# A change to a kernel

A Trainium2 kernel in raw Bass. Each change is traced through the code before it is run; then its result is given, and at the end why.

## The inputs

From the reference program:

~~~python
kernel_name = 'mk_vit_tower_cls_d1_tok_img256_0c0ded'
~~~

The reference program's inputs, by name, type and shape:

~~~text
x: float32 [16, 256, 56, 56]
cls_tok: float32 [1, 1, 256]
L0_tok_w1: float32 [768, 256]
L0_tok_b1: float32 [768]
L0_tok_w2: float32 [256, 256]
L0_tok_b2: float32 [256]
L0_tok_pos_emb: float32 [7, 7]
L0_attn_t: float32 [4]
L0_attn_w_qkv: float32 [256, 384]
L0_attn_mem_kv: float32 [2, 4, 32, 4]
L0_attn_w_out: float32 [128, 256]
L0_attn_b_out: float32 [256]
L0_attn_g_out: float32 [256]
L0_attn_g_pre: float32 [256]
L0_ffn_attention_mask: float32 [8, 1, 1, 4096]
L0_ffn_wr: float32 [256, 1]
L0_ffn_br: float32 [1]
L0_ffn_w1: float32 [256, 1024]
L0_ffn_b1: float32 [1024]
L0_ffn_w2: float32 [1024, 256]
L0_ffn_b2: float32 [256]
~~~

## The kernel

This version passes the check below. Parts that the changes do not touch are left out, as marked.

~~~python
from contextlib import ExitStack
import concourse.bass as bass
from concourse import mybir
from concourse.bass import ds
ALU = mybir.AluOpType
ACT = mybir.ActivationFunctionType
F32 = mybir.dt.float32
BF16 = mybir.dt.bfloat16
FP16 = mybir.dt.float16
I32 = mybir.dt.int32
AX = mybir.AxisListType.X
NB, C, HT, WD = 16, 256, 56, 56
WS, NH, E = 4, 8, 32
NWR = HT // WS
STEP = WS * WD
NTOK = HT * WD + 1
BLK = 32
NJ = STEP // BLK
TT = STEP // 2
KC = C // 128
NS = NB * NWR
HID, NMEM = 128, 4
# ... lines 23 to 26 left out
NSEL = NB * KK
NPAIR = (NSEL + 255) // 256
SLOTS = NPAIR * 2
SEG = 400
LASTROW = NTOK - 7 * SEG
EPS = 1e-5
# ... lines 33 to 35 left out
QSC = float(E ** -0.5)
OUTLAG = 4 + NWR
RING = 20
CR = 4
def link(eng, ins, sem, value):
    ins.then_inc(sem, 1)
    eng.wait_ge(sem, value)
def pool_waits(nc, dot, n):
    nc.gpsimd.tensor_tensor(dot[:, n:n + 1], dot[:, 0:1], dot[:, 0:1], ALU.add)
# ... lines 45 to 74 stand in the diff
    out, x2d, wd, clsd = A["out"], A["x2d"], A["wd"], A["clsd"]
    with ExitStack() as ctx:
        def sb(name, shape, dt=F32):
            return ctx.enter_context(nc.sbuf_tensor(name, shape, dt))
        bank = [ctx.enter_context(nc.psum_tensor(f"bank{n}", [128, 512], F32)) for n in range(8)]
        P_QV, P_K, P_SC, P_PV, P_W2, P_T, P_LIN, P_LK = bank
        w1T = sb("w1T", [128, KC, 6, 128]); b1c = sb("b1c", [128, 6])
        w2T = sb("w2T", [128, KC, C]); b2r = sb("b2r", [128, C])
        tbl = sb("tbl", [128, 2, STEP]); posr = sb("posr", [128, STEP])
        ident = sb("ident", [128, 128])
# ... lines 85 to 93 stand in the diff
        smx = sb("smx", [128, 2 * NJ]); ssm = sb("ssm", [128, 2 * NJ]); srec = sb("srec", [128, 2 * NJ])
        pT = sb("pT", [128, 2, 2 * NJ, BLK])
# ... lines 96 to 98 left out
        mhalf = sb("mhalf", [TT, 4])
# ... lines 100 to 102 left out
        qraw = sb("qraw", [TT, 8, 32]); qmx = sb("qmx", [TT, 8]); qsh = sb("qsh", [TT, 8, 32])
        qex = sb("qex", [TT, 8, 32]); qsm = sb("qsm", [TT, 8]); qrc = sb("qrc", [TT, 8]); qs = sb("qs", [TT, 8, 32])
# ... lines 105 to 111 stand in the diff
        h2 = sb("h2", [TT, 2, C]); bst2 = sb("bst2", [TT, 2, 6]); mv2 = sb("mv2", [TT, 2, 2]); r2 = sb("r2", [TT, 2])
        x2 = sb("x2", [TT, 2, 2, C]); bs = sb("bs", [TT, 2, 2, C]); wj = sb("wj", [TT, 2, C])
        ws0 = sb("ws0", [TT, 2]); wsv = sb("wsv", [TT, 2, 2])
        clsq = sb("clsq", [128, 1]); clso = sb("clso", [1, 2, C]); pdot = sb("pdot", [1, 8]); vdot = sb("vdot", [1, 4])
# ... lines 116 to 127 stand in the diff
        x_ld, st_d = (S["x_ld0"], S["x_ld1"]), (S["st_d0"], S["st_d1"])
        def stored(eng, e, s):
            eng.wait_ge(st_d[e], (s - e) * 24 + 48)
        def credit(eng, who):
            for n in steps[who]:
                eng.sem_inc(S[n], CR)
# ... lines 134 to 161 left out
        def group(ap):
            return ap[:].rearrange("p (g o) -> p g o", o=1).broadcast_to([ap.shape[0], ap.shape[1], 32])
# ... lines 164 to 186 left out
        with nc.Block() as block:
            @block.sync
            def _(sp):
                for dst, name in loads:
                    sp.dma_start(dst[:], A[name]).then_inc(S["w_ld"], 16)
                sp.dma_start(kcst[:, 1:1 + NMEM], A["memk"]).then_inc(S["w_ld"], 16)
                sp.dma_start(vst[1:1 + NMEM, 2 * NWR, :], A["memv"]).then_inc(S["w_ld"], 16)
                sp.dma_start(wd, A["wpad"]).then_inc(S["w_ld"], 16)
                sp.wait_ge(S["w_ld"], W_ALL)
            @block.vector
            def _(dve):
                dve.wait_ge(S["w_ld"], W_ALL)
                n = [0]
                def lnk(ins, k=None):
# ... lines 201 to 208 stand in the diff
                    lnk(nc.vector.tensor_copy(hh[:, 0, t, :], clsr[:]))
                layer_norm_1(hh[:, 0], 0, lnk, lambda name: (S["ini"], 1), lambda: dve.wait_ge(S["set_g"], 5),
# ... lines 211 to 213 left out
                dve.wait_ge(S["set_p"], 1)
                nc.vector.tensor_copy(xnT[:].rearrange("p k t -> p (k t)"), P_T[:, 0:KC * STEP]).then_inc(S["ini"], 1)
                dve.wait_ge(S["set_p"], 2)
# ... lines 217 to 225 left out
                nc.vector.tensor_tensor(qs[:], qex[:], group(qrc), ALU.mult).then_inc(S["ini"], 1)
                dve.wait_ge(S["set_p"], 3)
# ... lines 228 to 230 left out
            def _(act):
                act.wait_ge(S["ini"], 5)
                nc.scalar.activation(qex[:], qsh[:], ACT.Exp).then_inc(S["set_a"], 1)
                credit(act, "scalar")
# ... lines 235 to 240 stand in the diff
                lin_qv(pe)
                lin_k(pe).then_inc(S["set_p"], 1)
                pe.wait_ge(S["ini"], 6)
                transpose_q(pe).then_inc(S["set_p"], 1)
# ... lines 245 to 247 left out
            def _(pool):
                nc.gpsimd.memset(qblk[:], 0.0).then_inc(S["set_g"], 1)
                nc.gpsimd.memset(vblk[:], 0.0).then_inc(S["set_g"], 1)
                nc.gpsimd.memset(pdot[:], 0.0).then_inc(S["set_g"], 1)
                nc.gpsimd.memset(mhalf[:], -0.5).then_inc(S["set_g"], 1)
                pool.wait_ge(S["set_g"], 4)
                pool.wait_ge(S["ini"], 1)
                nc.gpsimd.tensor_tensor(pwo[:], pwi[:], mhalf[:], ALU.pow).then_inc(S["set_g"], 1)
                credit(pool, "gpsimd")
        with nc.Block() as block:
            @block.sync
            def _(sp):
                for e in range(2):
# ... lines 261 to 267 stand in the diff
                            .then_inc(x_ld[1 - e], 16)
# ... lines 269 to 278 stand in the diff
                        at(sp, "x2_d", s)
# ... lines 280 to 286 stand in the diff
                for e in range(2):
                    sp.wait_ge(st_d[e], 48 + 24 * NS)
                sp.wait_ge(S["cls_st"], 16 * NB)
# ... lines 290 to 354 stand in the diff
                def body(F, b, i, e, on):
                    if "mix" in on:
# ... lines 357 to 359 left out
                        for m in range(2):
                            ins = nc.scalar.activation(
                                oT[:, m, :].rearrange("p (r w c) -> p r w c", r=WS, c=WS),
                                P_PV[:, m * STEP:(m + 1) * STEP].rearrange("p (w r c) -> p r w c", r=WS, c=WS), ACT.Copy)
# ... lines 364 to 385 stand in the diff
                            .then_inc(S["ctx_e"], 1)
                    if "lin" in on:
                        s = F - 3
                        at(act, "tx_ps", s)
# ... lines 390 to 402 stand in the diff
                        for t in range(2):
                            ins = nc.scalar.activation(s1[:, ds(ring(F, 2, 2 * C) + t * C, C)], hh[:, e, t, :],
                                                       ACT.Identity, bias=nmr[:, e, t:t + 1], scale=asc[:, e, t:t + 1])
# ... lines 406 to 415 stand in the diff
                        for g in range(8):
                            act.wait_ge(S["ctx_t"], b * 8 - 8 + g + 1)
                            act.wait_ge(S["ctx_ps"], b * 8 - 8 + g + 1)
                            src = P_LK if g % 2 else P_K
# ... lines 420 to 424 left out
                        nc.scalar.activation(kT[:, NTOK - 1:KCOL], kcst[:], ACT.Copy).then_inc(S["kc_d"], 1)
                    if "lin" in on:
# ... lines 427 to 429 left out
                        nc.scalar.activation(qraw[:].rearrange("p (t g) d -> p t (g d)", t=2), p_lin3[:, :, 0:128],
                                             ACT.Copy).then_inc(S["q_cp"], 1)
                        i3 = i - 3 if not isinstance(i, int) or i >= 3 else i - 3 + NWR
                        nc.scalar.activation(vst[:, ds(i3 * 2, 2), :], p_lin3[:, :, 128:256], ACT.Copy)\
                            .then_inc(S["v_cp"], 1)
                        at(act, "lk_ps", s)
                        nc.scalar.activation(kT[:, ds(i3 * STEP, STEP)], P_LK[:, 0:STEP], ACT.Copy)\
                            .then_inc(S["k_cp"], 1)
                    if "tq" in on:
                        s = F - 4
# ... lines 440 to 450 stand in the diff
                def project(e, f, P, name):
# ... lines 452 to 457 left out
                def body(F, b, i, e, on):
                    if "attn" in on:
# ... lines 460 to 468 left out
                        ins.then_inc(S["sc_ps"], 1)
                    if "mix" in on:
# ... lines 471 to 474 left out
                        for n in range(2 * NJ):
                            ins = nc.tensor.matmul(P_PV[:, n * BLK:(n + 1) * BLK],
                                                   vblk[:, e, n, :, :].rearrange("p h q -> p (h q)"),
                                                   pT[:, e, n, :], start=True, stop=True)
# ... lines 479 to 489 stand in the diff
                        at(pe, "o_t", s)
# ... lines 491 to 496 left out
                    if "lin" in on:
                        s = F - 3
                        at(pe, "xn_d", s)
# ... lines 500 to 513 stand in the diff
                        for t in range(2):
                            ins = nc.tensor.matmul(P_K[0:TT, t * C:(t + 1) * C], qc[:, e, t * TT:(t + 1) * TT], Mw[:],
                                                   start=True, stop=True)
                        ins.then_inc(S["o2_ps"], 1)
                    if "ctx" in on:
                        pe.wait_ge(S["ctx_e"], b)
# ... lines 520 to 526 stand in the diff
                            if g >= 2:
                                pe.wait_ge(S["ctx_n"], b * 8 - 8 + g - 1)
                            P = P_LK if g % 2 else P_K
                            if g < 7:
                                for q in range(4):
                                    c0 = (4 * g + q) * TT
                                    ins = nc.tensor.transpose(P[0:TT, q * 128:(q + 1) * 128], kT[:, c0:c0 + TT], ident[:])
                            else:
                                ins = nc.tensor.transpose(P[0:1 + NMEM, 0:128], kT[:, NTOK - 1:KCOL], ident[:])
                            ins.then_inc(S["ctx_t"], 1)
# ... lines 537 to 565 left out
                    if "tq" in on:
# ... lines 567 to 569 left out
                        transpose_q(pe).then_inc(S["tq_ps"], 1)
                schedule(pe, body)
            @block.vector
            def _(dve):
                def body(F, b, i, e, on):
                    if "ctx" in on:
                        at(dve, "k_cp", F - 4)
# ... lines 577 to 583 stand in the diff
                        last_row = isinstance(i, int) and i == 0
# ... lines 585 to 590 left out
                        ins.then_inc(S["sm_a"], 1)
                        at(dve, "sm_a", s)
# ... lines 593 to 598 stand in the diff
                        at(dve, "s1_d", s - 2)
# ... lines 600 to 602 left out
                        ins.then_inc(S["h_a"], 1)
# ... lines 604 to 687 stand in the diff
            @block.sync
            def _(sp):
                sp.dma_start(ob[0:G, 0, :], clsd).then_inc(S["fin_ld"], 16)
                sp.wait_ge(S["fin_d"], 8)
                sp.dma_start(out[:, 0, :], bs[0:G, 0, 0, :]).then_inc(S["fin_st"], 16)
                sp.dma_start(x2d[:, 0, :], x2[0:G, 0, 0, :]).then_inc(S["fin_st"], 16)
                sp.dma_start(wd[:, 0:1], wsv[0:G, 0, 0:1], allow_slow_non_contiguous=True)\
                    .then_inc(S["fin_st"], 16)
                sp.wait_ge(S["fin_st"], 48)
# ... lines 697 to 699 left out
                nc.gpsimd.tensor_tensor(ors[0:G, 0:1], onr[0:G, 0:1], mhalf[0:G, 0:1], ALU.pow).then_inc(S["fin_p"], 1)
                pool.wait_ge(S["fin_d"], 7)
                nc.gpsimd.tensor_tensor(r2[0:G, 0:1], v2[0:G, 0:1], mhalf[0:G, 0:1], ALU.pow).then_inc(S["fin_p"], 1)
            @block.scalar
            def _(act):
                act.wait_ge(S["fin_d"], 1)
                nc.scalar.activation(osq[0:G, 0, :], ob[0:G, 1, :], ACT.Square, scale=float(C) ** -0.5,
                                     accum_out=oss[0:G, 0:1]).then_inc(S["fin_a"], 1)
            @block.vector
            def _(dve):
                n = [0]
                def lnk(ins):
# ... lines 712 to 718 stand in the diff
                lnk(nc.vector.scalar_tensor_tensor(out=ou[0:G, 0, :], in0=ob[0:G, 1, :], scalar=ors[0:G, 0:1],
# ... lines 720 to 724 left out
                dve.wait_ge(S["fin_p"], 2)
                nc.vector.tensor_scalar(x2[0:G, 0, 0, :], h2[0:G, 0, :], mv2[0:G, 0, 0:1], r2[0:G, 0:1],
                                        ALU.subtract, ALU.mult).then_inc(S["fin_x"], 1)
# ... lines 728 to 734 left out
def select_program(nc, A, ctx):
    wd = A["wd"]
    def sb(name, shape, dt=F32):
        return ctx.enter_context(nc.sbuf_tensor(name, shape, dt))
    ids = sb("ids", [128, SLOTS], I32)
    with ExitStack() as tmp:
        def tb(name, shape, dt=F32):
            return tmp.enter_context(nc.sbuf_tensor(name, shape, dt))
# ... lines 743 to 757 left out
        S = {n: tmp.enter_context(nc.semaphore("sel_" + n)) for n in "ld c cn cp n r rd pr prd l0 l mm lst".split()}
# ... lines 759 to 761 left out
        with nc.Block() as block:
# ... lines 763 to 771 left out
                def lnk(ins, v):
                    link(dve, ins, S["c"], v)
# ... lines 774 to 827 left out
            def _(pe):
# ... lines 829 to 839 left out
                def add(q, v, start, stop):
# ... lines 841 to 852 left out
def feed_forward_program(nc, A, ids):
    with ExitStack() as ctx:
        def sb(name, shape, dt=F32):
            return ctx.enter_context(nc.sbuf_tensor(name, shape, dt))
# ... lines 857 to 865 left out
        S = {n: ctx.enter_context(nc.semaphore("ff_" + n)) for n in
             "dot ld ix g0 g1 xt xc h0 h1 h2 h3 e y ya ym wc w s0 s1".split()}
# ... lines 868 to 879 left out
        with nc.Block() as block:
# ... lines 881 to 933 left out
            def _(pe):
                def turn(p, e):
                    pe.wait_ge(g[e], (p - e) * 16 + 32)
                    pe.wait_ge(S["xc"], p + 2)
                    for t in range(2):
                        for k in range(KC):
                            ins = nc.tensor.transpose(P_X[:, k * 256 + t * 128:k * 256 + (t + 1) * 128],
                                                      xg[:, e, t, k * 128:(k + 1) * 128], idn[:])
                    ins.then_inc(S["xt"], 1)
                def up(p, e):
                    pe.wait_ge(S["xc"], p + 3)
                    for n in range(4):
                        pe.wait_ge(S["e"], (p + 1) * 4 + n + 1)
                        for m in range(2):
                            for k in range(KC):
                                hb = 2 * n + m
                                ins = nc.tensor.matmul(P_H[n][:, m * 256:(m + 1) * 256], w1[:, k, hb * 128:(hb + 1) * 128],
                                                       xgT[:, e, k, :], start=(k == 0), stop=(k == KC - 1))
                        ins.then_inc(S[f"h{n}"], 1)
                def down(p, e):
                    pe.wait_ge(S["ya"], p + 1)
                    pe.wait_ge(S["e"], (p + 2) * 4 + 4)
                    for t in range(2):
                        for hb in range(NHB):
                            ins = nc.tensor.matmul(P_Y[e][:, t * C:(t + 1) * C], hT[:, e, hb, t * 128:(t + 1) * 128],
                                                   w2[:, hb, :], start=(hb == 0), stop=(hb == NHB - 1))
                    ins.then_inc(S["y"], 1)
# ... lines 961 to 963 left out
                turn(0, 0)
# ... lines 965 to 976 stand in the diff
                act.wait_ge(S["ld"], 16 * len(loads))
                act.sem_inc(S["e"], 8)
                def body(p, e, last):
                    act.wait_ge(S["y"], p + 1)
                    for n in range(4):
                        act.wait_ge(S[f"h{n}"], p + 1)
                        for m in range(2):
                            hb = 2 * n + m
                            ins = nc.scalar.activation(hT[:, e, hb, :], P_H[n][:, m * 256:(m + 1) * 256],
                                                       ACT.Gelu_apprx_tanh, bias=b1[:, hb:hb + 1])
                        ins.then_inc(S["e"], 1)
                pairs(act, body)
            @block.vector
            def _(dve):
                dve.wait_ge(S["ld"], 16 * len(loads))
                dve.sem_inc(S["xc"], 2)
# ... lines 993 to 1002 stand in the diff
                        ins = nc.vector.tensor_tensor_reduce(wsj[:, t, :], xg[:, e, t, :], wr[:], 1.0, 0.0, ALU.mult,
                                                             ALU.add, wg[:, t:t + 1])
                    ins.then_inc(S["w"], 1)
                    dve.wait_ge(S["w"], p + 3)
                    nc.vector.tensor_scalar(wgb[:, e, :], wg[:], br[:, 0:1], None, ALU.add).then_inc(S["wc"], 1)
                def second(p, e, last):
                    dve.wait_ge(S["y"], p + 3)
                    nc.vector.tensor_tensor(yb[:, e], P_Y[e][:].rearrange("p (t c) -> p t c", t=2),
                                            b2[:].rearrange("p (o c) -> p o c", o=1).broadcast_to([128, 2, C]), ALU.add)\
                        .then_inc(S["ya"], 1)
                    dve.wait_ge(S["ya"], p + 3)
                    dve.wait_ge(S["wc"], p + 3)
                    dve.wait_ge(st[e], (p - e) * 16 + 0) if not isinstance(p, int) or p >= 2 else None
# ... lines 1016 to 1028 stand in the diff
    f = {n: np.asarray(a) for n, a in inputs.items()}
    x = np.concatenate([f["x"][:, :, WS // 2:], f["x"][:, :, :WS // 2]], axis=2)
# ... lines 1031 to 1097 left out
~~~

## The check

Each version is built for the chip and then run in the instruction-level simulator with its race detector on. The run must end, and the outputs must be finite and agree with the reference within bounds. A version can fail by a data race, a semaphore race, a deadlock, NaN or inf, wrong values, a read of memory that it has not written, or a refusal by the build. The simulator fills memory that was never written with NaN and refuses most reads of bytes that still belong to an earlier tile.

## Change 1, to the kernel above

~~~diff
--- before.py
+++ after.py
@@ -45,30 +45,38 @@
 def schedule(eng, body):
     stages = ("proj", "attn", "mix", "lin", "tq")
     every = set(stages)
+    def ctx(i):
+        return {"ctx"} if i == 3 else set()
     for f in range(6):
         body(f, 0, f, f % 2, {n for lag, n in enumerate(stages) if f >= lag})
     with eng.Fori(6, NWR - 1, 2) as i:
         body(i, 0, i, 0, every)
         body(i + 1, 0, i + 1, 1, every)
-    for i in range(4):
-        body(NWR + i, 1, i, i % 2, every | ({"ctx"} if i == 3 else set()))
-    with eng.Fori(1, NB - 1) as b:
+    for i in range(6):
+        body(NWR + i, 1, i, i % 2, every | {n for n, k in (("out", 4), ("fin", 5)) if i >= k} | ctx(i))
+    every = every | {"out", "fin"}
+    with eng.Fori(6, NWR - 1, 2) as i:
+        body(i + NWR, 1, i, 0, every)
+        body(i + (NWR + 1), 1, i + 1, 1, every)
+    for i in range(6):
+        body(2 * NWR + i, 2, i, i % 2, every | ctx(i))
+    with eng.Fori(2, NB - 1) as b:
         base = eng.snap(b * NWR)
-        with eng.Fori(4, NWR - 1, 2) as i:
+        with eng.Fori(6, NWR - 1, 2) as i:
             F = eng.snap(base + i)
-            body(F, b, i, 0, every | {"out"})
-            body(F + 1, b, i + 1, 1, every | {"out"})
-        for i in range(4):
-            body(base + NWR + i, b + 1, i, i % 2, every | {"out"} | ({"ctx"} if i == 3 else set()))
-    with eng.Fori(4, NWR - 1, 2) as i:
-        body(i + (NS - NWR), NB - 1, i, 0, every | {"out"})
-        body(i + (NS - NWR + 1), NB - 1, i + 1, 1, every | {"out"})
-    for i in range(4):
-        on = {n for lag, n in enumerate(stages) if i < lag}
-        body(NS + i, NB, i, i % 2, on | {"out"} | ({"ctx"} if i == 3 else set()))
-    with eng.Fori(4, 3 + NWR, 2) as i:
-        body(i + NS, NB, i, 0, {"out"})
-        body(i + (NS + 1), NB, i + 1, 1, {"out"})
+            body(F, b, i, 0, every)
+            body(F + 1, b, i + 1, 1, every)
+        for i in range(6):
+            body(base + NWR + i, b + 1, i, i % 2, every | ctx(i))
+    with eng.Fori(6, NWR - 1, 2) as i:
+        body(i + (NS - NWR), NB - 1, i, 0, every)
+        body(i + (NS - NWR + 1), NB - 1, i + 1, 1, every)
+    for i in range(6):
+        body(NS + i, NB, i, i % 2, {n for lag, n in enumerate(stages) if i < lag} | {"out", "fin"} | ctx(i))
+    with eng.Fori(6, 3 + NWR, 2) as i:
+        body(i + NS, NB, i, 0, {"out", "fin"})
+        body(i + (NS + 1), NB, i + 1, 1, {"out", "fin"})
+    body(NS + 4 + NWR, NB, 4 + NWR, 0, {"fin"})
 def ring(F, lag, size):
     return ((F - lag) % RING) * size
 def attention_program(nc, A):
@@ -85,9 +93,9 @@
         gpre = sb("gpre", [128, KC]); wlin = sb("wlin", [128, KC, 3 * HID])
         wout = sb("wout", [128, C]); hmask = sb("hmask", [128, 128])
         bor = sb("bor", [128, C]); gor = sb("gor", [128, C]); wrr = sb("wrr", [128, C]); brr = sb("brr", [128, 1])
+        bvr = sb("bvr", [128, 2, TT])
         xw = sb("xw", [128, 2, KC, STEP])
-        qlin = sb("qlin", [128, 2, STEP]); klin = sb("klin", [128, 2, 2, STEP])
-        vlin = sb("vlin", [128, 2, STEP]); vtr = sb("vtr", [128, 2, STEP])
+        klin = sb("klin", [128, 2, 2, STEP])
         qblk = sb("qblk", [128, 2, 2 * NJ, 4, BLK]); vblk = sb("vblk", [128, 2, 2 * NJ, 4, BLK])
         sc = sb("sc", [128, 2 * NJ, BLK]); scs = sb("scs", [128, 2 * NJ, BLK])
         pr = sb("pr", [128, 2 * NJ, BLK]); prn = sb("prn", [128, 2 * NJ, BLK])
@@ -105,7 +113,7 @@
         kT = sb("kT", [128, KCOL]); kcst = sb("kcst", [128, 1 + NMEM])
         vst = sb("vst", [TT, 2 * NWR + 1, HID]); kN = sb("kN", [TT, 2, 4 * 128])
         kmx = sb("kmx", [128, 1]); nkmx = sb("nkmx", [128, 1]); ksum = sb("ksum", [128, 1]); krc = sb("krc", [128, 1])
-        ctxT = sb("ctxT", [128, 128]); Mw = sb("Mw", [128, C])
+        ctxT = sb("ctxT", [128, 128]); Mw = sb("Mw", [128, C]); Mq = sb("Mq", [128, C]); boq = sb("boq", [128, C])
         qc = sb("qc", [128, 2, STEP])
         ob = sb("ob", [TT, 2, C]); osq = sb("osq", [TT, 2, C]); oss = sb("oss", [TT, 2])
         onr = sb("onr", [TT, 2]); ors = sb("ors", [TT, 2]); v2 = sb("v2", [TT, 2]); ou = sb("ou", [TT, 2, C])
@@ -116,12 +124,12 @@
         clss = sb("clss", [TT, C]); clsr = sb("clsr", [TT, C])
         S = {}
         steps = dict(tensor="q_ps k_ps v_ps sc_ps pv_ps w2_ps tx_ps lin_ps lk_ps tq_ps o2_ps".split(),
-                     scalar="q_lin k_lin v_lin sm_e o_t xnt q_cp v_cp k_cp qm_e q_t o2_q s1_d".split(),
-                     vector="v_tr sm_a sm_s sm_p sm_t h_a ln_v v2_d ln_s xn_d qm_s qm_d o2_a u_d x2_d w_dn".split(),
-                     gpsimd="ln_p or_p r2_p qb vb qc_d h2_d bs_d".split())
+                     scalar="qb k_lin sm_e o_t xnt q_cp v_cp k_cp qm_e q_t o2_q s1_d".split(),
+                     vector="vb sm_a sm_s sm_p sm_t h_a ln_v v2_d ln_s xn_d qm_s qm_d u_d x2_d w_dn".split(),
+                     gpsimd="ln_p or_p r2_p qc_d h2_d bs_d".split())
         for n in sum(steps.values(), []) + ("or_c x_ld0 x_ld1 w_ld ini sm_c ln_c qm_c o2_c st_d0 st_d1 ctx_m ctx_e ctx_t "
                                             "ctx_n ctx_ps ctx_c ctx_x ctx_mp ctx_mw cls_ps cls_c cls_st kc_d "
-                                            "set_d set_p set_a set_g tbl_d fin_x fin_p fin_ld fin_d fin_a fin_st").split():
+                                            "bv_d bv_p set_d set_p set_a set_g tbl_d fin_x fin_p fin_ld fin_d fin_a fin_st").split():
             S[n] = ctx.enter_context(nc.semaphore(n))
         def at(eng, name, s):
             eng.wait_ge(S[name], s + (1 + CR))
@@ -201,8 +209,14 @@
                     n[0] += 1
                     link(dve, ins, S["set_d"], n[0])
                 lnk(nc.vector.memset(vdot[:], 0.0))
+                for m in range(2):
+                    ins = nc.vector.tensor_copy(bvr[:, m, :], b1c[:, 4 + m:5 + m].broadcast_to([128, TT]))
+                ins.then_inc(S["bv_d"], 1)
+                dve.wait_ge(S["bv_p"], 1)
+                lnk(nc.vector.tensor_tensor(b2r[0:TT], b2r[0:TT], P_W2[0:TT, 0:C], ALU.add))
                 for v in range(2):
                     nc.vector.tensor_tensor(tbl[:, v, :], tbl[:, v, :], posr[:], ALU.add).then_inc(S["tbl_d"], 1)
+                lnk(nc.vector.tensor_scalar(boq[:], bor[:], 1.0 / (HID // 32), None, ALU.mult))
                 for k in range(KC):
                     lnk(nc.vector.tensor_scalar(wlin[:, k, :], wlin[:, k, :], gpre[:, k:k + 1], None, ALU.mult))
                 for t in range(2):
@@ -235,6 +249,10 @@
             @block.tensor
             def _(pe):
                 pe.wait_ge(S["w_ld"], W_ALL)
+                pe.wait_ge(S["bv_d"], 1)
+                for m in range(2):
+                    ins = nc.tensor.matmul(P_W2[0:TT, 0:C], bvr[:, m, :], w2T[:, m, :], start=(m == 0), stop=(m == 1))
+                ins.then_inc(S["bv_p"], 1)
                 pe.wait_ge(S["ini"], 3)
                 transpose_xn(pe).then_inc(S["set_p"], 1)
                 pe.wait_ge(S["ini"], 4)
@@ -261,7 +279,14 @@
                     sp.sem_inc(st_d[e], 48)
                 sp.dma_start(xw[:, 0], A["xw"][0]).then_inc(x_ld[0], 16)
                 o3, x3, w1d = A["out_rows"], x2d.rearrange("b n c -> (b n) c"), wd.rearrange("b n -> (b n)")
+                def value(n):
+                    return n if isinstance(n, int) else sp.snap(n)
                 def body(F, b, i, e, on):
+                    if "fin" in on:
+                        s = F - OUTLAG - 1
+                        bo = b - 1 if not isinstance(i, int) or i > OUTLAG - NWR else b - 2
+                        r0 = value(s * STEP + bo + 1)
+                        w0 = value(s * STEP + bo * (8 * SEG - NWR * STEP) + 1)
                     if "proj" in on:
                         at(sp, "v_ps", F - 1)
                         sp.dma_start(xw[:, 1 - e:2 - e], A["xw"][ds(F + 1, 1)].rearrange("s p k t -> p s k t"))\
@@ -269,10 +294,8 @@
                     if "ctx" in on:
                         sp.wait_ge(S["cls_c"], b)
                         sp.dma_start(clsd[ds(b - 1, 1), :], clso[0:1, 0, :]).then_inc(S["cls_st"], 16)
-                    if "out" in on:
-                        s = F - OUTLAG
-                        bo = b - 1 if not isinstance(i, int) or i >= 4 else b - 2
-                        r0 = s * STEP + bo + 1
+                    if "fin" in on:
+                        e = 1 - e
                         at(sp, "bs_d", s)
                         sp.dma_start(o3[ds(r0, STEP), :].rearrange("(t p) c -> p t c", p=TT), bs[:, e])\
                             .then_inc(st_d[e], 16)
@@ -280,7 +303,7 @@
                         sp.dma_start(x3[ds(r0, STEP), :].rearrange("(t p) c -> p t c", p=TT), x2[:, e])\
                             .then_inc(st_d[e], 16)
                         at(sp, "w_dn", s)
-                        sp.dma_start(w1d[ds(s * STEP + bo * (8 * SEG - NWR * STEP) + 1, STEP)]
+                        sp.dma_start(w1d[ds(w0, STEP)]
                                      .rearrange("(t p) -> p t", p=TT), wsv[:, e, :],
                                      allow_slow_non_contiguous=True).then_inc(st_d[e], 16)
                 schedule(sp, body)
@@ -290,65 +313,39 @@
                 sp.wait_ge(x_ld[0], 8 * NS + 16)
             @block.gpsimd
             def _(pool):
-                def blocks(dst, src, dot):
-                    pool_waits(nc, pdot, dot)
-                    for h in range(4):
-                        r = slice(32 * h, 32 * h + 32)
-                        ins = nc.gpsimd.tensor_copy(dst[r, :, h, :], src[r].rearrange("p m (j q) -> p (m j) q", q=BLK))
-                    return ins
                 def body(F, b, i, e, on):
                     if "out" in on:
                         s = F - OUTLAG
-                        if "proj" in on:
-                            at(pool, "vb", F - 1)
                         at(pool, "q_t", s)
                         at(pool, "o2_ps", s - 2)
-                        pool_waits(nc, pdot, 2)
+                        pool_waits(nc, pdot, 1)
                         nc.gpsimd.tensor_copy(qc[:, e, :], qTs[:, ds(ring(F, OUTLAG, STEP), STEP)])\
                             .then_inc(S["qc_d"], 1)
-                    if "proj" in on:
-                        at(pool, "q_lin", F)
-                        at(pool, "sc_ps", F - 2)
-                        if "out" in on:
-                            at(pool, "qc_d", F - OUTLAG)
-                            at(pool, "bs_d", F - OUTLAG - 1)
-                        else:
-                            at(pool, "vb", F - 1)
-                        blocks(qblk[:, e], qlin, 1).then_inc(S["qb"], 1)
+                    if "fin" in on:
+                        at(pool, "v2_d", F - OUTLAG - 1)
+                        nc.gpsimd.tensor_tensor(r2[:], v2[:], mhalf[:, 0:2], ALU.pow).then_inc(S["r2_p"], 1)
                     if "mix" in on:
-                        s = F - 2
-                        at(pool, "ln_v", s)
-                        if "proj" in on:
-                            at(pool, "qb", F)
+                        at(pool, "ln_v", F - 2)
                         nc.gpsimd.tensor_tensor(pwo[:], pwi[:], mhalf[:], ALU.pow).then_inc(S["ln_p"], 1)
-                    if "proj" in on:
-                        at(pool, "v_tr", F)
-                        at(pool, "pv_ps", F - 2)
-                        if "mix" in on:
-                            at(pool, "ln_p", F - 2)
-                        else:
-                            at(pool, "qb", F)
-                        blocks(vblk[:, e], vtr, 4).then_inc(S["vb"], 1)
+                    if "fin" in on:
+                        s = F - OUTLAG - 1
+                        at(pool, "x2_d", s)
+                        at(pool, "h2_d", s)
+                        stored(pool, 1 - e, s)
+                        nc.gpsimd.tensor_tensor(bs[:, 1 - e], h2[:], x2[:, 1 - e], ALU.add).then_inc(S["bs_d"], 1)
                     if "out" in on:
                         s = F - OUTLAG
-                        if "proj" in on:
-                            at(pool, "vb", F)
                         at(pool, "o2_q", s)
-                        pool_waits(nc, pdot, 3)
+                        pool_waits(nc, pdot, 2)
                         nc.gpsimd.tensor_scalar(onr[:], oss[:], TINY2, None, ALU.max).then_inc(S["or_c"], 1)
                         pool.wait_ge(S["or_c"], s + 1)
                         nc.gpsimd.tensor_tensor(ors[:], onr[:], mhalf[:, 0:2], ALU.pow).then_inc(S["or_p"], 1)
                         at(pool, "u_d", s)
                         at(pool, "s1_d", s)
                         at(pool, "x2_d", s - 1)
+                        at(pool, "bs_d", s - 1)
                         nc.gpsimd.tensor_tensor(h2[:].rearrange("p t c -> p (t c)"), ou[:].rearrange("p t c -> p (t c)"),
                                                 s1[:, ds(ring(F, OUTLAG, 2 * C), 2 * C)], ALU.add).then_inc(S["h2_d"], 1)
-                        at(pool, "v2_d", s)
-                        nc.gpsimd.tensor_tensor(r2[:], v2[:], mhalf[:, 0:2], ALU.pow).then_inc(S["r2_p"], 1)
-                        at(pool, "x2_d", s)
-                        at(pool, "h2_d", s)
-                        stored(pool, e, s)
-                        nc.gpsimd.tensor_tensor(bs[:, e], h2[:], x2[:, e], ALU.add).then_inc(S["bs_d"], 1)
                 schedule(pool, body)
             @block.scalar
             def _(act):
@@ -364,22 +361,32 @@
                         ins.then_inc(S["o_t"], 1)
                     if "proj" in on:
                         at(act, "q_ps", F)
-                        at(act, "qb", F - 1)
-                        for m in range(2):
-                            ins = nc.scalar.activation(qlin[:, m, :], P_QV[:, m * STEP:(m + 1) * STEP], ACT.Identity,
-                                                       bias=b1c[:, m:m + 1])
-                        ins.then_inc(S["q_lin"], 1)
+                        at(act, "sc_ps", F - 2)
+                        for h in range(4):
+                            r = slice(32 * h, 32 * h + 32)
+                            for m in range(2):
+                                ins = nc.scalar.activation(
+                                    qblk[r, e, m * NJ:(m + 1) * NJ, h, :],
+                                    P_QV[r, m * STEP:(m + 1) * STEP].rearrange("p (j q) -> p j q", q=BLK),
+                                    ACT.Identity, bias=b1c[r, m:m + 1])
+                        ins.then_inc(S["qb"], 1)
+                    if "attn" in on:
+                        s = F - 1
+                        at(act, "sm_s", s)
+                        at(act, "sm_p", s - 1)
+                        nc.scalar.activation(pr[:], scs[:], ACT.Exp).then_inc(S["sm_e"], 1)
+                    if "tq" in on:
+                        s = F - 4
+                        at(act, "qm_s", s)
+                        at(act, "qm_d", s - 1)
+                        nc.scalar.activation(qex[:], qsh[:], ACT.Exp).then_inc(S["qm_e"], 1)
+                    if "proj" in on:
                         at(act, "k_ps", F)
                         at(act, "sc_ps", F - 2)
                         for m in range(2):
                             ins = nc.scalar.activation(klin[:, e, m, :], P_K[:, m * STEP:(m + 1) * STEP], ACT.Identity,
                                                        bias=b1c[:, 2 + m:3 + m])
                         ins.then_inc(S["k_lin"], 1)
-                    if "attn" in on:
-                        s = F - 1
-                        at(act, "sm_s", s)
-                        at(act, "sm_p", s - 1)
-                        nc.scalar.activation(pr[:], scs[:], ACT.Exp).then_inc(S["sm_e"], 1)
                     if "ctx" in on:
                         act.wait_ge(S["ctx_m"], b)
                         nc.scalar.activation(kT[:], kT[:], ACT.Exp, bias=nkmx[:, 0:1], accum_out=ksum[:, 0:1])\
@@ -390,13 +397,6 @@
                         at(act, "lk_ps", s - 1)
                         nc.scalar.activation(xnT[:].rearrange("p k t -> p (k t)"), P_T[:, 0:KC * STEP], ACT.Copy)\
                             .then_inc(S["xnt"], 1)
-                    if "proj" in on:
-                        at(act, "v_ps", F)
-                        at(act, "v_tr", F - 1)
-                        for m in range(2):
-                            ins = nc.scalar.activation(vlin[:, m, :], P_QV[:, m * STEP:(m + 1) * STEP], ACT.Identity,
-                                                       bias=b1c[:, 4 + m:5 + m])
-                        ins.then_inc(S["v_lin"], 1)
                     if "mix" in on:
                         s = F - 2
                         at(act, "ln_s", s)
@@ -406,10 +406,10 @@
                         ins.then_inc(S["s1_d"], 1)
                     if "out" in on:
                         s = F - OUTLAG
-                        at(act, "o2_a", s)
+                        at(act, "o2_ps", s)
                         at(act, "u_d", s - 1)
                         for t in range(2):
-                            ins = nc.scalar.activation(osq[:, t, :], ob[:, t, :], ACT.Square, scale=float(C) ** -0.5,
+                            ins = nc.scalar.activation(osq[:, t, :], P_K[0:TT, t * C:(t + 1) * C], ACT.Square, scale=float(C) ** -0.5,
                                                        accum_out=oss[:, t:t + 1])
                         ins.then_inc(S["o2_q"], 1)
                     if "ctx" in on:
@@ -440,11 +440,6 @@
                         at(act, "tq_ps", s)
                         nc.scalar.activation(qTs[:, ds(ring(F, 4, STEP), STEP)], P_T[:, 0:STEP], ACT.Copy)\
                             .then_inc(S["q_t"], 1)
-                    if "lin" in on:
-                        s = F - 3
-                        at(act, "qm_s", s)
-                        at(act, "qm_d", s - 1)
-                        nc.scalar.activation(qex[:], qsh[:], ACT.Exp).then_inc(S["qm_e"], 1)
                 schedule(act, body)
             @block.tensor
             def _(pe):
@@ -479,11 +474,11 @@
                         ins.then_inc(S["pv_ps"], 1)
                     if "proj" in on:
                         pe.wait_ge(x_ld[e], (F - e) * 8 + 16)
-                        at(pe, "v_lin", F - 1)
+                        at(pe, "vb", F - 1)
                         project(e, 0, P_QV, "q_ps")
                         at(pe, "k_lin", F - 1)
                         if "out" in on:
-                            at(pe, "o2_a", F - OUTLAG - 1)
+                            at(pe, "u_d", F - OUTLAG - 1)
                         project(e, 2, P_K, "k_ps")
                     if "mix" in on:
                         s = F - 2
@@ -500,14 +495,14 @@
                         at(pe, "q_t", s - 2)
                         transpose_xn(pe).then_inc(S["tx_ps"], 1)
                     if "proj" in on:
-                        at(pe, "q_lin", F)
+                        at(pe, "qb", F)
                         project(e, 4, P_QV, "v_ps")
                     if "out" in on:
                         s = F - OUTLAG
                         at(pe, "qc_d", s)
                         bo = b - 1 if not isinstance(i, int) or i >= 4 else b - 2
                         pe.wait_ge(S["ctx_mw"], bo + 1)
-                        at(pe, "o2_a", s - 1)
+                        at(pe, "u_d", s - 1)
                         if "proj" in on:
                             at(pe, "k_lin", F)
                         pe.wait_ge(S["ctx_n"], (bo + 1) * 8)
@@ -520,7 +515,7 @@
                         at(pe, "k_cp", F - 4)
                         at(pe, "k_lin", F) if "proj" in on else None
                         if "out" in on:
-                            at(pe, "o2_a", F - OUTLAG)
+                            at(pe, "u_d", F - OUTLAG)
                         at(pe, "q_cp", F - 4)
                         at(pe, "v_cp", F - 4)
                         def turn(g):
@@ -577,7 +572,7 @@
                         if not isinstance(b, int) or b > 1:
                             dve.wait_ge(S["kc_d"], b - 1)
                             dve.wait_ge(S["ctx_e"], b - 1)
-                        link(dve, nc.vector.tensor_reduce(kmx[:], kT[:], AX, ALU.max), S["ctx_c"], b * 2 - 1)
+                        link(dve, nc.vector.tensor_reduce(kmx[:], kT[:], AX, ALU.max), S["ctx_c"], b * 3 - 2)
                         nc.vector.tensor_scalar(nkmx[:], kmx[:], -1.0, None, ALU.mult).then_inc(S["ctx_m"], 1)
                     if "attn" in on:
                         s, p = F - 1, 1 - e
@@ -593,6 +588,35 @@
                         link(dve, nc.vector.tensor_reduce(smx[:], sc[:], AX, ALU.max), S["sm_c"], s * 3 + 1)
                         at(dve, "sm_e", s - 1)
                         nc.vector.tensor_tensor(scs[:], sc[:], group(smx), ALU.subtract).then_inc(S["sm_s"], 1)
+                    if "tq" in on:
+                        s = F - 4
+                        at(dve, "qm_e", s)
+                        link(dve, nc.vector.tensor_reduce(qsm[:], qex[:], AX, ALU.add), S["qm_c"], s * 3 + 2)
+                        link(dve, nc.vector.reciprocal(qrc[:], qsm[:]), S["qm_c"], s * 3 + 3)
+                        at(dve, "tq_ps", s - 1)
+                        nc.vector.tensor_tensor(qs[:], qex[:], group(qrc), ALU.mult).then_inc(S["qm_d"], 1)
+                    if "fin" in on:
+                        s = F - OUTLAG - 1
+                        at(dve, "h2_d", s)
+                        for t in range(2):
+                            ins = nc.vector.bn_stats(bst2[:, t, :], h2[:, t, :])
+                        link(dve, ins, S["o2_c"], s * 3 + 1)
+                        nc.vector.tensor_copy(vdot[:, 2:3], vdot[:, 0:1])
+                        for t in range(2):
+                            ins = nc.vector.bn_aggr(mv2[:, t, :], bst2[:, t, :])
+                        link(dve, ins, S["o2_c"], s * 3 + 2)
+                        nc.vector.tensor_scalar(v2[:], mv2[:, :, 1], EPS, None, ALU.add).then_inc(S["v2_d"], 1)
+                    if "attn" in on:
+                        s, p = F - 1, 1 - e
+                        at(dve, "sm_e", s)
+                        link(dve, nc.vector.tensor_reduce(ssm[:], pr[:], AX, ALU.add), S["sm_c"], s * 3 + 2)
+                        link(dve, nc.vector.reciprocal(srec[:], ssm[:]), S["sm_c"], s * 3 + 3)
+                        nc.vector.tensor_tensor(prn[:], pr[:], group(srec), ALU.mult).then_inc(S["sm_p"], 1)
+                    if "attn" in on:
+                        at(dve, "sm_p", s)
+                        at(dve, "pv_ps", s - 2)
+                        nc.vector.transpose(pT[:, p].rearrange("p n q -> p (n q)"),
+                                            prn[:].rearrange("p n q -> p (n q)")).then_inc(S["sm_t"], 1)
                     if "mix" in on:
                         s = F - 2
                         at(dve, "w2_ps", s)
@@ -604,84 +628,60 @@
                         at(dve, "h_a", s)
                         layer_norm_1(hh[:, e], e, lambda ins, k: link(dve, ins, S["ln_c"], s * 5 + k),
                                      lambda name: (S[name], 1), lambda: at(dve, "ln_p", s), lambda: at(dve, "tx_ps", s - 1))
-                    if "attn" in on:
-                        s, p = F - 1, 1 - e
-                        at(dve, "sm_e", s)
-                        link(dve, nc.vector.tensor_reduce(ssm[:], pr[:], AX, ALU.add), S["sm_c"], s * 3 + 2)
-                        link(dve, nc.vector.reciprocal(srec[:], ssm[:]), S["sm_c"], s * 3 + 3)
-                        nc.vector.tensor_tensor(prn[:], pr[:], group(srec), ALU.mult).then_inc(S["sm_p"], 1)
-                    if "attn" in on:
-                        at(dve, "sm_p", s)
-                        at(dve, "pv_ps", s - 2)
-                        nc.vector.transpose(pT[:, p].rearrange("p n q -> p (n q)"),
-                                            prn[:].rearrange("p n q -> p (n q)")).then_inc(S["sm_t"], 1)
-                    if "proj" in on:
-                        at(dve, "v_lin", F)
-                        at(dve, "vb", F - 1)
-                        nc.vector.transpose(vtr[:].rearrange("p m q -> p (m q)"),
-                                            vlin[:].rearrange("p m q -> p (m q)")).then_inc(S["v_tr"], 1)
-                    if "out" in on:
-                        s = F - OUTLAG
-                        at(dve, "o2_ps", s)
-                        at(dve, "o2_q", s - 1)
-                        nc.vector.tensor_tensor(
-                            ob[:], P_K[0:TT, :].rearrange("p (t c) -> p t c", t=2),
-                            bor[0:TT, :].rearrange("p (o c) -> p o c", o=1).broadcast_to([TT, 2, C]), ALU.add)\
-                            .then_inc(S["o2_a"], 1)
-                        at(dve, "or_p", s)
-                        at(dve, "h2_d", s - 1)
-                        for t in range(2):
-                            ins = nc.vector.scalar_tensor_tensor(out=ou[:, t, :], in0=ob[:, t, :], scalar=ors[:, t:t + 1],
-                                                                 in1=gor[0:TT, :], op0=ALU.mult, op1=ALU.mult)
-                        ins.then_inc(S["u_d"], 1)
-                        at(dve, "h2_d", s)
-                        for t in range(2):
-                            ins = nc.vector.bn_stats(bst2[:, t, :], h2[:, t, :])
-                        link(dve, ins, S["o2_c"], s * 3 + 1)
-                        nc.vector.tensor_copy(vdot[:, 2:3], vdot[:, 0:1])
-                        for t in range(2):
-                            ins = nc.vector.bn_aggr(mv2[:, t, :], bst2[:, t, :])
-                        link(dve, ins, S["o2_c"], s * 3 + 2)
-                        nc.vector.tensor_scalar(v2[:], mv2[:, :, 1], EPS, None, ALU.add).then_inc(S["v2_d"], 1)
+                    if "fin" in on:
+                        s, o = F - OUTLAG - 1, 1 - e
                         at(dve, "r2_p", s)
                         at(dve, "bs_d", s - 2)
-                        stored(dve, e, s)
+                        stored(dve, o, s)
                         for t in range(2):
-                            ins = nc.vector.tensor_scalar(x2[:, e, t, :], h2[:, t, :], mv2[:, t, 0:1], r2[:, t:t + 1],
+                            ins = nc.vector.tensor_scalar(x2[:, o, t, :], h2[:, t, :], mv2[:, t, 0:1], r2[:, t:t + 1],
                                                           ALU.subtract, ALU.mult)
                         ins.then_inc(S["x2_d"], 1)
                         at(dve, "x2_d", s)
                         for t in range(2):
-                            ins = nc.vector.tensor_tensor_reduce(wj[:, t, :], x2[:, e, t, :], wrr[0:TT, :], 1.0, 0.0, ALU.mult,
+                            ins = nc.vector.tensor_tensor_reduce(wj[:, t, :], x2[:, o, t, :], wrr[0:TT, :], 1.0, 0.0, ALU.mult,
                                                                  ALU.add, ws0[:, t:t + 1])
                         link(dve, ins, S["o2_c"], s * 3 + 3)
-                        nc.vector.tensor_scalar(wsv[:, e, :], ws0[:], brr[0:TT, 0:1], None, ALU.add).then_inc(S["w_dn"], 1)
+                        nc.vector.tensor_scalar(wsv[:, o, :], ws0[:], brr[0:TT, 0:1], None, ALU.add).then_inc(S["w_dn"], 1)
+                    if "proj" in on:
+                        at(dve, "v_ps", F)
+                        at(dve, "pv_ps", F - 2)
+                        for h in range(4):
+                            r = slice(32 * h, 32 * h + 32)
+                            ins = nc.vector.transpose(vblk[r, e, :, h, :],
+                                                      P_QV[r, 0:2 * STEP].rearrange("p (n q) -> p n q", q=BLK))
+                        ins.then_inc(S["vb"], 1)
                     if "ctx" in on:
                         dve.wait_ge(S["ctx_e"], b)
                         if not isinstance(b, int) or b > 1:
                             dve.wait_ge(S["ctx_mw"], b - 1)
-                        link(dve, nc.vector.reciprocal(krc[:], ksum[:]), S["ctx_c"], b * 2)
+                        link(dve, nc.vector.reciprocal(krc[:], ksum[:]), S["ctx_c"], b * 3 - 1)
                         dve.wait_ge(S["ctx_ps"], b * 8 + 2)
                         nc.vector.tensor_tensor(ctxT[:], P_LIN[:, 0:128], hmask[:], ALU.mult).then_inc(S["ctx_x"], 1)
                         dve.wait_ge(S["ctx_mp"], b)
                         if "out" in on:
                             at(dve, "o2_ps", F - OUTLAG)
-                        nc.vector.tensor_scalar(Mw[:], P_LIN[:, 256:512], krc[:, 0:1], QSC, ALU.mult, ALU.mult).then_inc(S["ctx_mw"], 1)
+                        link(dve, nc.vector.tensor_scalar(Mq[:], P_LIN[:, 256:512], krc[:, 0:1], QSC, ALU.mult, ALU.mult),
+                             S["ctx_c"], b * 3)
+                        nc.vector.tensor_tensor(Mw[:], Mq[:], boq[:], ALU.add).then_inc(S["ctx_mw"], 1)
                         dve.wait_ge(S["cls_ps"], b)
                         if not isinstance(b, int) or b > 1:
                             dve.wait_ge(S["cls_st"], b * 16 - 16)
                         nc.vector.tensor_copy(clso[0:1, 0, :], P_LIN[0:1, 0:C]).then_inc(S["cls_c"], 1)
+                    if "out" in on:
+                        s = F - OUTLAG
+                        at(dve, "or_p", s)
+                        at(dve, "h2_d", s - 1)
+                        for t in range(2):
+                            ins = nc.vector.scalar_tensor_tensor(out=ou[:, t, :], in0=P_K[0:TT, t * C:(t + 1) * C], scalar=ors[:, t:t + 1],
+                                                                 in1=gor[0:TT, :], op0=ALU.mult, op1=ALU.mult)
+                        ins.then_inc(S["u_d"], 1)
                     if "lin" in on:
                         s = F - 3
                         at(dve, "q_cp", s)
                         link(dve, nc.vector.tensor_reduce(qmx[:], qraw[:], AX, ALU.max), S["qm_c"], s * 3 + 1)
                         at(dve, "qm_e", s - 1)
                         nc.vector.tensor_tensor(qsh[:], qraw[:], group(qmx), ALU.subtract).then_inc(S["qm_s"], 1)
-                        at(dve, "qm_e", s)
-                        link(dve, nc.vector.tensor_reduce(qsm[:], qex[:], AX, ALU.add), S["qm_c"], s * 3 + 2)
-                        link(dve, nc.vector.reciprocal(qrc[:], qsm[:]), S["qm_c"], s * 3 + 3)
-                        at(dve, "tq_ps", s - 1)
-                        nc.vector.tensor_tensor(qs[:], qex[:], group(qrc), ALU.mult).then_inc(S["qm_d"], 1)
                 schedule(dve, body)
         G = NB
         with nc.Block() as block:
@@ -712,7 +712,7 @@
                     n[0] += 1
                     link(dve, ins, S["fin_d"], n[0])
                 dve.wait_ge(S["fin_ld"], 16)
-                lnk(nc.vector.tensor_tensor(ob[0:G, 1, :], ob[0:G, 0, :], bor[0:G], ALU.add))
+                lnk(nc.vector.tensor_copy(ob[0:G, 1, :], ob[0:G, 0, :]))
                 dve.wait_ge(S["fin_a"], 1)
                 lnk(nc.vector.tensor_scalar(onr[0:G, 0:1], oss[0:G, 0:1], TINY2, None, ALU.max))
                 dve.wait_ge(S["fin_p"], 1)
@@ -965,12 +965,18 @@
                 up(0, 0)
                 turn(1, 1)
                 up(1, 1)
+                turn(2, 0)
                 down(0, 0)
-                with pe.Fori(2, NPAIR - 1, 2) as p:
+                with pe.Fori(2, NPAIR - 3, 2) as p:
                     for e in range(2):
-                        turn(p + e, e)
                         up(p + e, e)
+                        turn(p + e + 1, 1 - e)
                         down(p + e - 1, 1 - e)
+                up(NPAIR - 2, 0)
+                turn(NPAIR - 1, 1)
+                down(NPAIR - 3, 1)
+                up(NPAIR - 1, 1)
+                down(NPAIR - 2, 0)
                 down(NPAIR - 1, 1)
             @block.scalar
             def _(act):
@@ -993,10 +999,11 @@
                 dve.sem_inc(S["ya"], 2)
                 dve.sem_inc(S["w"], 2)
                 dve.sem_inc(S["wc"], 2)
-                def first(p, e, last):
+                def turned(p, e):
                     dve.wait_ge(S["xt"], p + 3)
                     dve.wait_ge(S["h3"], p - 1) if not isinstance(p, int) or p >= 2 else None
                     nc.vector.tensor_copy(xgT[:, e].rearrange("p k t -> p (k t)"), P_X[:]).then_inc(S["xc"], 1)
+                def weigh(p, e):
                     dve.wait_ge(g[e], (p - e) * 16 + 32)
                     dve.wait_ge(S["wc"], p + 2)
                     for t in range(2):
@@ -1016,13 +1023,22 @@
                     for t in range(2):
                         ins = nc.vector.tensor_scalar(ym[:, e, t, :], yb[:, e, t, :], wgb[:, e, t:t + 1], None, ALU.mult)
                     ins.then_inc(S["ym"], 1)
-                first(0, 0, False)
-                first(1, 1, False)
+                turned(0, 0)
+                weigh(0, 0)
+                turned(1, 1)
+                weigh(1, 1)
+                turned(2, 0)
                 second(0, 0, False)
-                with dve.Fori(2, NPAIR - 1, 2) as p:
+                weigh(2, 0)
+                with dve.Fori(2, NPAIR - 3, 2) as p:
                     for e in range(2):
-                        first(p + e, e, False)
+                        turned(p + e + 1, 1 - e)
                         second(p + e - 1, 1 - e, False)
+                        weigh(p + e + 1, 1 - e)
+                turned(NPAIR - 1, 1)
+                second(NPAIR - 3, 1, False)
+                weigh(NPAIR - 1, 1)
+                second(NPAIR - 2, 0, False)
                 second(NPAIR - 1, 1, True)
 def lay_out(inputs):
     import numpy as np
~~~

### Trace

1. Hunks in order.
- `schedule`: six-step unrolled heads, new stage "fin" one step after "out", ctx still at i == 3, a trailing `body(NS + 4 + NWR, ...)`.
- Buffers: `bvr`, `Mq`, `boq` added; `qlin`, `vlin`, `vtr` dropped.
- Semaphores: `qb` moves to scalar, `vb` to vector; `q_lin`, `v_lin`, `v_tr`, `o2_a` go; `bv_d`, `bv_p` come.
- Set-up: v bias folded into `b2r` through P_W2; `boq` = `bor`/4.
- SP: stores move to "fin", buffer `1 - e`, offsets snapped.
- Pool: block copies removed; r2, bs move to "fin".
- ACT: writes `qblk` from P_QV; Exp of q moves to "tq"; Square reads P_K.
- PE: waits renamed `vb`, `qb`, `u_d`.
- DVE: reordered; transposes P_QV into `vblk`; `Mq` then `Mw`; `ou` reads P_K; "out" now follows "ctx".
- Final block: `bor` add becomes a copy.
- Feed-forward: turn of the next pair pulled forward.

2. Schedule counts. NWR = 14, OUTLAG = 18, NS = 224. The old `Fori(4, NWR - 1, 2)` covered 4 to 13 with an exclusive end, so `Fori(6, 13, 2)` gives 6, 8, 10, 12. "out" starts at F = 18 (b 1, i 4, s 0) and "fin" at F = 19 (i 5, s 0). In the tail, `Fori(6, 17, 2)` reaches F = NS + 17: out s = 223, fin s = 222; the extra body at NS + 18 does fin s = 223. Every step is done once.

3. Parity and rows of "fin". s = F - 19 has the opposite parity to F, matching `1 - e`. `i > OUTLAG - NWR` means i >= 5 gives bo = b - 1; F = 14b + 5 gives s = 14(b - 1), image b - 1. At i = 4, s = 14(b - 1) - 1, image b - 2. Both are right. The store count is 48 + 24(s - e) before step s on a buffer, and 48 + 24·224 at the end, agreeing with the final wait.

4. Is the bias folding exact? Attention rows sum to 1, so v bias contributes bv·W2, which `bvr` times `w2T` over two halves puts into each of 112 rows. The q softmax sums to 1 in each of four groups, so adding `boq` = bor/4 to every row of `Mw` yields bor. `Mq` is linked through `ctx_c` = 3b before `Mw` reads it, and the three links per b are 3b-2, 3b-1, 3b. The class row now takes the copy, since its bias would come through `Mw`; the line that makes that row is not printed.

5. Set-up handshake. DVE increments `bv_d` on its second copy and waits `bv_p`; PE's first waits are `w_ld` and `bv_d`. No cycle. The main pipeline uses P_W2 only after that block.

6. P_QV turnover. PE writes q after `at(pe, "vb", F - 1)`; ACT reads after `q_ps` F; PE writes v after `qb` F; DVE reads after `v_ps` F. One reader or writer at a time. `qblk[e]` is guarded by `sc_ps` F - 2, `vblk[e]` by `pv_ps` F - 2. The zeros outside the diagonal blocks stay from the Pool memsets.

7. Operands. ACT writes 32-partition slices of `qblk` from P_QV at the same quadrant, with a matching bias slice. The DVE transpose takes a PSUM fp32 input and a strided SBUF output of 14 blocks of 32×32 in 32 partitions. The Trainium skill describes DVE's transpose as working on 32×32 blocks; it does not say whether a three-dimensional pattern is taken. That stays a small doubt about the build. Space shrinks: 5376 bytes per partition go, 2944 come.

8. P_K with both ACT and DVE reading. The Trainium skill counts two engines reading one bank and quadrant as a PSUM collision. Here Square increments `o2_q`, Pool then produces `or_p`, and DVE's `ou` waits `or_p`, so the reads are serial. The next k projection waits `u_d` F - OUTLAG - 1, which covers the last read.

9. Is `u_d` available everywhere PE now waits for it? It was `o2_a`, early in DVE's old "out" block, which stood before DVE's second "ctx" block. Now "out" stands after it. PE in "ctx" has, before `def turn(g)`: `if "out" in on: at(pe, "u_d", F - OUTLAG)`. That is the current step's value, not the preceding one.

10. Run b = 1: F = 17, "out" is absent, so PE does not wait on `u_d`. The turns run, `ctx_ps` advances, and DVE finishes ctx.

11. Run b = 2, i = 3: F = 31, `every` contains "out". PE issues o2 for s = 13 (its waits need `u_d` 12, present), then in ctx waits `u_d` >= 13 + 5 = 18. DVE's increments through F = 30 cover s = 0 to 12: 13, plus credit 4, gives 17. The eighteenth is DVE's "out" at F = 31.

12. DVE at F = 31 reaches "ctx" first: `dve.wait_ge(S["ctx_e"], b)` can be met, since ACT needs only `ctx_m` there. Then comes `dve.wait_ge(S["ctx_ps"], b * 8 + 2)`, which is 18. ACT's wait `b * 8 - 8 + g + 1` at b = 1, g = 0 needs 1 before copying the first turned group, so the semaphore must be seeded; a seed of 2 and eight groups fit 8b + 2. After b = 1 it stands at 10. The remaining eight come from PE's context groups, which consume copies of turns made behind the `u_d` wait.

13. Can anything else release it? `u_d` is incremented only in DVE's "out". ACT's copies wait `ctx_t`, which comes from PE's turns. Pool can finish `or_p` 13, but DVE does not arrive to use it. DVE also waits `ctx_mp` and `cls_ps` later in the same block. PE holds for DVE and DVE holds for PE: a closed cycle on in-order streams, independent of timing.

14. Feed-forward, briefly. `turn(2, 0)` needs `xc` >= 4, met by seed 2 plus two copies; `turned(2, 0)` needs `h3` >= 1, from `up(0, 0)`. The gather's waits are not printed. This block runs after the attention program in any case.

15. Weighing. Arithmetic, bank order and stage counts hold in the printed lines. The transpose pattern is a slight risk at build. The cycle at F = 31 between PE's `u_d` wait and DVE's `ctx_ps` wait occurs on every schedule, before later stages matter. The forecast is a deadlock in the second image's context step.

Verdict before the run: it deadlocks (chance of passing: 4 in 100).

### Result

The version deadlocked.

~~~text
DeadlockException: Deadlock detected!
simulate(): machine quiescent with 6 timeline(s) still parked — deadlock:
  Core 0: DVE waits for PE, PE waits for DVE.
  The program has branches, so an instruction said to be still to come may never run.
  Core 0: DVE is stuck at I-8633 (TensorTensor, kernel.py:660): ctx_ps (Sem159) is 10 and must be >= 18. PE I-5585 (Matmult, kernel.py:536) would add 1, but comes 12 instructions after I-5572, where PE is stuck; 23 more instructions would add to it.
  Core 0: PE is stuck at I-5572 (EventSemaphore, just before kernel.py:528): u_d (Sem135) is 17 and must be >= 18. DVE I-8645 (TensorScalarPtr, kernel.py:676) would add 1, but comes 8 instructions after I-8633, where DVE is stuck; 20 more instructions would add to it.
  Core 0: PL is stuck at I-1154 (EventSemaphore, just before kernel.py:347): u_d (Sem135) is 17 and must be >= 18. DVE I-8645 (TensorScalarPtr, kernel.py:676) would add 1, but comes 8 instructions after I-8633, where DVE is stuck; 20 more instructions would add to it.
  Core 0: SP is stuck at I-388 (DMACopy, kernel.py:296): cls_c (Sem165) is 1 and must be >= 2. DVE I-8641 (TensorCopy, kernel.py:670) would add 1, but comes 5 instructions after I-8633, where DVE is stuck; 2 more instructions would add to it.
  Core 0: ACT is stuck at I-2871 (EventSemaphore, just before kernel.py:421): ctx_t (Sem157) is 8 and must be >= 9. PE I-5576 (Matmult, kernel.py:528) would add 1, but comes 4 instructions after I-5572, where PE is stuck; 23 more instructions would add to it.
~~~

## Trying a fix

Steps 9 and 11 to 13 of the trace found it: PE at `u_d` 17 of 18, DVE at `ctx_ps` 10 of 18. P_K must stay guarded before the turns, so DVE's "out" has to precede its second "ctx" block, as it did before.

~~~diff
--- before.py
+++ after.py
@@ -652,4 +652,12 @@
                                                       P_QV[r, 0:2 * STEP].rearrange("p (n q) -> p n q", q=BLK))
                         ins.then_inc(S["vb"], 1)
+                    if "out" in on:
+                        s = F - OUTLAG
+                        at(dve, "or_p", s)
+                        at(dve, "h2_d", s - 1)
+                        for t in range(2):
+                            ins = nc.vector.scalar_tensor_tensor(out=ou[:, t, :], in0=P_K[0:TT, t * C:(t + 1) * C], scalar=ors[:, t:t + 1],
+                                                                 in1=gor[0:TT, :], op0=ALU.mult, op1=ALU.mult)
+                        ins.then_inc(S["u_d"], 1)
                     if "ctx" in on:
                         dve.wait_ge(S["ctx_e"], b)
@@ -669,12 +677,4 @@
                             dve.wait_ge(S["cls_st"], b * 16 - 16)
                         nc.vector.tensor_copy(clso[0:1, 0, :], P_LIN[0:1, 0:C]).then_inc(S["cls_c"], 1)
-                    if "out" in on:
-                        s = F - OUTLAG
-                        at(dve, "or_p", s)
-                        at(dve, "h2_d", s - 1)
-                        for t in range(2):
-                            ins = nc.vector.scalar_tensor_tensor(out=ou[:, t, :], in0=P_K[0:TT, t * C:(t + 1) * C], scalar=ors[:, t:t + 1],
-                                                                 in1=gor[0:TT, :], op0=ALU.mult, op1=ALU.mult)
-                        ins.then_inc(S["u_d"], 1)
                     if "lin" in on:
                         s = F - 3
~~~

PE issues o2 before its context turns, ACT's Square precedes its context copies, and Pool makes `or_p` without the current context. DVE can therefore raise `u_d` to 18 before waiting for `ctx_ps`. No count or buffer changes. The tail has the same order and is cured too. What remains is the part the deadlock hid, among it the tail's "fin" steps and the feed-forward turns moved ahead of `down`, whose gather waits are not printed. Passing is likely. Chance of passing: 85 in 100.

The patched version passed the check.

The run confirms that the wait cycle is gone and that the unrolled tail and feed-forward order pass; no chip run was made. The patch cures the fault. It gives up the later place of DVE's "out": in a step with both blocks, the work of DVE's second "ctx" block now stands behind `or_p` of that step. The run tested the change's other hunks together, so none is proven alone.

## Why change 1 failed

The rule comes from the code: on an in-order engine, an increment must not stand behind a wait that is met only after another engine has seen that increment. Before the change, `o2_a` was raised in DVE's "out" block above the second "ctx" block, which kept PE's wait before the turns harmless.

A chip would hang too: the Trainium skill names an unsatisfiable set of semaphore waits as a cause of kernel hangs.

The trace in hindsight. The forecast of a deadlock was right. Steps 9 and 11 to 13 decided it, and they hold. Recounted, the space in step 7 also holds: added 896 + 2048 = 2944 bytes, removed 3 · 1792 = 5376.

Step 12 inferred the seed of `ctx_ps` from ACT's wait, the seed line being left out; the message's 10 fits it. Step 14 left the gather's waits open, and step 4 the class row's line; the patched version passes with both as they are. The doubt in step 7 settles as well: the kernel built, and the same transpose passes in the patched version.

To carry over. When a block that increments a semaphore is moved below another block on the same in-order engine, check whether any wait in that other block can be met only after another engine has passed a wait for the moved increment, and run the first step where both blocks are active.
